# A change to a kernel

A Trainium2 kernel in raw Bass. Each change is traced through the code before it is run; then its result is given, and at the end why.

## The inputs

From the reference program:

~~~python
kernel_name = 'mk_cond_resid_d2_seqx_r2_a05498'
_drawn_inputs = setup_inputs
def setup_inputs(seed: int=0):
    np.random.seed(seed)
    _w = jnp.asarray
    def _rec_inputs():
        import jax
        import jax.numpy as jnp
        _rk = jax.random.key(seed)
        x = -0.000125 + 0.9999 * jax.random.normal(jax.random.fold_in(_rk, 1), (32, 128, 512), jnp.float32)
        _lenS = 128 - jax.random.randint(jax.random.fold_in(_rk, 7), (32,), 0, max(1, 128 // 4) + 1, jnp.int32)
        _lenS2 = 128 - jax.random.randint(jax.random.fold_in(_rk, 8), (32,), 0, max(1, 128 // 4) + 1, jnp.int32)
        cond_1024 = -0.00493535 + 1.00056 * jax.random.normal(jax.random.fold_in(_rk, 11), (32, 512), jnp.float32)
        return (x, cond_1024)
    x, cond_1024 = _rec_inputs()
    def _L0_cond_setup():
        import jax, jax.numpy as jnp
        import numpy as np
        N, T, D, H = (64, 256, 512, 512)
        key = jax.random.key(seed)
        k1, k2, k3, k4 = jax.random.split(key, 4)
        x = jax.random.normal(k1, (N, T, D), dtype=jnp.float32)
        h0 = jax.random.normal(k2, (N, H), dtype=jnp.float32)
        Wx = jax.random.normal(k3, (D, H), dtype=jnp.float32) / np.sqrt(D)
        Wh = jax.random.normal(k4, (H, H), dtype=jnp.float32) / np.sqrt(H)
        b = jnp.zeros((H,), dtype=jnp.float32)
        return {'x': x, 'h0': h0, 'Wx': Wx, 'Wh': Wh, 'b': b}
    _L0_cond_all = _L0_cond_setup()
    _L0_cond_in = {k: v for k, v in _L0_cond_all.items() if k in ('Wx', 'Wh', 'b')}
    del _L0_cond_all
    def _L1_cond_setup():
        import jax, jax.numpy as jnp
        import numpy as np
        import math
        N, T, D, H = (64, 256, 512, 512)
        key = jax.random.key(seed)
        k1, k2, k3, k4 = jax.random.split(key, 4)
        x = jax.random.normal(k1, (N, T, D), dtype=jnp.float32)
        h0 = jax.random.normal(k2, (N, H), dtype=jnp.float32)
        Wx = jax.random.normal(k3, (D, 4 * H), dtype=jnp.float32) / math.sqrt(D)
        Wh = jax.random.normal(k4, (H, 4 * H), dtype=jnp.float32) / math.sqrt(H)
        b = jnp.zeros((4 * H,), dtype=jnp.float32)
        return {'x': x, 'h0': h0, 'Wx': Wx, 'Wh': Wh, 'b': b}
    _L1_cond_all = _L1_cond_setup()
    _L1_cond_in = {k: v for k, v in _L1_cond_all.items() if k in ('Wx', 'Wh', 'b')}
    del _L1_cond_all
    return {'x': x, 'cond_1024': cond_1024, 'L0_cond_Wx': _L0_cond_in['Wx'], 'L0_cond_Wh': _L0_cond_in['Wh'], 'L0_cond_b': _L0_cond_in['b'], 'L1_cond_Wx': _L1_cond_in['Wx'], 'L1_cond_Wh': _L1_cond_in['Wh'], 'L1_cond_b': _L1_cond_in['b']}
def setup_inputs(seed=0):
    import zlib
    import numpy as np
    out = dict(_drawn_inputs(seed))
    spreads = {'L0_cond_b': (0.0, 0.1), 'L1_cond_b': (0.0, 0.295)}
    factors = {}
    for name, (base, spread) in spreads.items():
        noise = np.random.default_rng([zlib.crc32(name.encode()), seed]).standard_normal(out[name].shape)
        drawn = base * np.exp(spread * noise) if base else spread * noise
        out[name] = jnp.asarray(drawn.astype(out[name].dtype))
    for name, factor in factors.items():
        out[name] = (out[name] * factor).astype(out[name].dtype)
    return out
~~~

## The kernel

This version passes the check below. Lines that stand in the diff are not repeated here, as marked.

~~~python
from contextlib import ExitStack
import concourse.bass as bass
from concourse import mybir
ALU = mybir.AluOpType
ACT = mybir.ActivationFunctionType
F32 = mybir.dt.float32
F32R = mybir.dt.float32r
F16 = mybir.dt.float16
I32 = mybir.dt.int32
P = 128
TG = 4
DMA = 16
LAG_GROUPS = 3
LAG = LAG_GROUPS * TG
NX = 10
def rnn_lstm_kernel(nc, x, h0, WxR, WhR, bR, WxL, WhL, bL, out):
    B, T, D = x.shape
    H = WhR.shape[0]
    J = H // P
    G = WhL.shape[1] // H
    GH = G * H
    GU = G * P
    NG = T // TG
    assert D == H and B * J == P and TG * B == P and J == TG and GU == 512 and B == 32
    ctx = ExitStack()
    with ctx:
        def sb(name, shape, dt=F32):
            return ctx.enter_context(nc.sbuf_tensor(name, shape, dt))
        def bank(name):
            return ctx.enter_context(nc.psum_tensor(name, [P, 512], F32))
        def sem(name):
            return ctx.enter_context(nc.semaphore(name))
        whl_raw = [sb(f"whl_raw{k}", [P, GH]) for k in range(J)]
        wxl_raw = [sb(f"wxl_raw{k}", [P, GH]) for k in range(J)]
        whl = [[sb(f"whl_hi{k}", [P, GH], F16) for k in range(J)], [sb(f"whl_lo{k}", [P, GH], F16) for k in range(J)]]
        wxl = [[sb(f"wxl_hi{k}", [P, GH], F16) for k in range(J)], [sb(f"wxl_lo{k}", [P, GH], F16) for k in range(J)]]
        wxr_hi = sb("wxr_hi", [P, J, H], F32R)
        wxr_lo = sb("wxr_lo", [P, J, H], F32R)
        whr = sb("whr", [P, J, H])
        wxr_raw = wxl_raw[J - 1]
        bias_l = sb("bias_l", [P, GU])
        bias_r = sb("bias_r", [P, P])
        xb = [sb(f"xb{i}", [P, TG, P]) for i in range(NX)]
        xT = sb("xT", [P, J, TG, B])
        xT_hi = [sb(f"xT_hi{i}", [P, J, P], F32R) for i in range(2)]
        xT_lo = [sb(f"xT_lo{i}", [P, J, P], F32R) for i in range(2)]
        yT = sb("yT", [P, J, TG, B])
        yT_hi = [sb(f"yT_hi{i}", [P, J, TG, B], F16) for i in range(2)]
        yT_lo = [sb(f"yT_lo{i}", [P, J, TG, B], F16) for i in range(2)]
        xr = [sb(f"xr{i}", [P, TG, P]) for i in range(2)]
        h0n = sb("h0n", [P, P])
        h0T = sb("h0T", [P, P])
        pre_r = sb("pre_r", [P, P])
        h_r = [sb(f"h_r{i}", [P, P]) for i in range(2)]
        hT_r = sb("hT_r", [P, J, B])
        pre_l = sb("pre_l", [P, GU])
        gates = sb("gates", [P, GU])
        fc = sb("fc", [P, P])
        ig = sb("ig", [P, P])
# ... lines 60 to 70 stand in the diff
        w_scale = sb("w_scale", [P, 2])
        w_unit = sb("w_unit", [P, 1])
# ... lines 73 to 87 stand in the diff
        s_whl = [sem(f"whl_loaded{k}") for k in range(J)]
        s_wxl = [sem(f"wxl_loaded{k}") for k in range(J)]
        x_in = [sem(f"x_loaded{i}") for i in range(NX)]
        c_zero = sem("c_zeroed")
        h0_turned = sem("h0_turned")
# ... lines 93 to 99 stand in the diff
        w_split = [sem("whl_split"), sem("wxl_split")]
        w_split_pool = [sem("whl_split_pool"), sem("wxl_split_pool")]
        x_turned = sem("x_turned")
# ... lines 103 to 109 stand in the diff
        xr_done = sem("xr_row_done")
        rnn_mm = sem("rnn_product")
        rnn_pre = sem("rnn_preactivation")
        rnn_h = sem("rnn_h")
        rnn_hT = sem("rnn_h_turned")
        y_done = sem("y_step")
        y_turned = sem("y_turned")
        y_high = sem("y_high")
        y_split = sem("y_split")
        xl_mm = sem("xl_product")
        lstm_mm = sem("lstm_product")
        lstm_pre = sem("lstm_preactivation")
        lstm_act = sem("lstm_activation")
# ... lines 123 to 146 stand in the diff
            if value > 0:
                eng.wait_ge(s, value)
        def group(step):
            return step // TG, step % TG
# ... lines 151 to 209 stand in the diff
                nc.gpsimd.tensor_tensor(xb[g % NX][:, t, :], xb[g % NX][:, t, :], h_l[s % 2][:, :], ALU.add).then_inc(out_done, 1)
            def add_y(r):
                g, t = group(r)
                if t == 0:
                    x_loaded(pool, g)
                    pool.wait_ge(x_turned, g + 1)
                    pool.wait_ge(x_peaked, g + 1)
                pool.wait_ge(rnn_h, r + 1)
                nc.gpsimd.tensor_tensor(xb[g % NX][:, t, :], xb[g % NX][:, t, :], h_r[r % 2][:, :], ALU.add).then_inc(y_done, 1)
# ... lines 219 to 243 stand in the diff
                    add_out(k - LAG)
                if 0 <= k < T:
# ... lines 246 to 265 stand in the diff
                nc.scalar.activation(xT_hi[g % 2][:, :, :].rearrange("p k m -> p (k m)"),
# ... lines 267 to 277 stand in the diff
                wait(act, rnn_pre, r - 2 * TG + 1)
                for j in range(J):
                    done = nc.scalar.activation(xr[g % 2][quarter(j), t, :], ps_xr[g % 2][quarter(t), j * P:(j + 1) * P], ACT.Copy)
                done.then_inc(xr_out, 1)
            def weight_high(of, k):
                act.wait_ge(w_step[of], W_STEPS)
                factor = w_scale[:, of:of + 1]
                if k in SCALED_FOR_POOL:
                    nc.scalar.activation(raw[of][k][:, :], raw[of][k][:, :], ACT.Copy, scale=factor).then_inc(w_scaled, 1)
                    act.wait_ge(w_scaled, 2 * of + SCALED_FOR_POOL.index(k) + 1)
                    factor = 1.0
                nc.scalar.activation(split[of][0][k][:, :], raw[of][k][:, :], ACT.Copy, scale=factor).then_inc(w_high[of], 1)
            def gate_values(s):
                act.wait_ge(lstm_pre, 2 * s + 1)
                nc.scalar.activation(gates[:, 0:2 * P], pre_l[:, 0:2 * P], ACT.Sigmoid).then_inc(lstm_act, 1)
                act.wait_ge(lstm_pre, 2 * s + 2)
                nc.scalar.activation(gates[:, 3 * P:GU], pre_l[:, 3 * P:GU], ACT.Tanh).then_inc(lstm_act, 1)
                nc.scalar.activation(gates[:, 2 * P:3 * P], pre_l[:, 2 * P:3 * P], ACT.Sigmoid).then_inc(lstm_act, 1)
            def cell_tanh(s):
                act.wait_ge(lstm_c, s + 1)
                nc.scalar.activation(tanh_c[:, :], c[:, :], ACT.Tanh).then_inc(lstm_act, 1)
            def rnn_tanh(r):
                act.wait_ge(rnn_pre, r + 1)
                wait(act, y_done, r - 1)
                nc.scalar.activation(h_r[r % 2][:, :], pre_r[:, :], ACT.Tanh).then_inc(rnn_h, 1)
# ... lines 303 to 310 stand in the diff
                if 0 <= k < T:
                    rnn_tanh(k)
                if 0 <= k + 2 < T:
                    row_out(k + 2)
                if t == 0 and 0 <= n + 2 < NG:
                    x_hi(n + 2)
                if t == 1 and 0 <= n + 1 - LAG_GROUPS < NG:
                    y_hi(n + 1 - LAG_GROUPS)
                for of, chunk in W_HIGH_AT.get(k, []):
                    weight_high(of, chunk)
        @block.vector
# ... lines 322 to 337 stand in the diff
                wait(dve, x_split, g)
                nc.vector.transpose(xT[:, :, :, :].rearrange("p k t b -> p t k b"),
                                    xb[g % NX][:, :, :].rearrange("p t (k b) -> p t k b", k=J)).then_inc(x_turned, 1)
            def x_lo(g):
                dve.wait_ge(x_high, g + 1)
                nc.vector.tensor_tensor(xT_lo[g % 2][:, :, :].rearrange("p k m -> p (k m)"),
                                        xT[:, :, :, :].rearrange("p k t b -> p (k t b)"),
                                        xT_hi[g % 2][:, :, :].rearrange("p k m -> p (k m)").bitcast(F32),
                                        ALU.subtract).then_inc(x_split, 1)
            def peak_of_x(g):
                x_loaded(dve, g)
                nc.vector.tensor_reduce(peaks[:, X_PEAK + g:X_PEAK + g + 1], xb[g % NX][:, :, :].rearrange("p t u -> p (t u)"),
                                        mybir.AxisListType.X, ALU.max, apply_absolute_value=True).then_inc(x_peaked, 1)
            def turn_y(g):
                dve.wait_ge(y_done, TG * (g + 1))
                wait(dve, y_split, g)
                nc.vector.transpose(yT[:, :, :, :].rearrange("p k t b -> p t k b"),
                                    xb[g % NX][:, :, :].rearrange("p t (k b) -> p t k b", k=J)).then_inc(y_turned, 1)
            def y_lo(g):
# ... lines 357 to 369 stand in the diff
                nc.vector.tensor_scalar(w_power[:, col].bitcast(I32), w_peak[:, col].bitcast(I32), 0x7F800000, None,
                                        ALU.bitwise_and).then_inc(done, 1)
                dve.wait_ge(done, 3)
                nc.vector.tensor_scalar(w_inverse[:, col], w_power[:, col], 2.0 ** -14, None, ALU.mult).then_inc(done, 1)
                dve.wait_ge(done, 4)
                nc.vector.reciprocal(w_scale[:, col], w_inverse[:, col]).then_inc(done, 1)
                dve.wait_ge(done, 5)
                if of == OF_X:
                    dve.wait_ge(w_step[OF_H], W_STEPS)
# ... lines 379 to 416 stand in the diff
                    dve.wait_ge(s_bias_l, DMA * J)
                dve.wait_ge(lstm_mm, s + 1)
                for half in (0, 1):
                    cols = slice(half * 2 * P, (half + 1) * 2 * P)
                    nc.vector.scalar_tensor_tensor(out=pre_l[:, cols], in0=ps_l[s % 2][:, cols], scalar=unscale[:, g:g + 1],
                                                   in1=bias_l[:, cols], op0=ALU.mult, op1=ALU.add).then_inc(lstm_pre, 1)
                dve.wait_ge(lstm_act, 4 * s + 1)
                if s == 0:
                    dve.wait_ge(c_zero, 1)
                wait(dve, lstm_c, s)
                nc.vector.tensor_tensor(fc[:, :], gates[:, P:2 * P], c[:, :], ALU.mult).then_inc(lstm_fc, 1)
                dve.wait_ge(lstm_act, 4 * s + 2)
                nc.vector.tensor_tensor(ig[:, :], gates[:, 0:P], gates[:, 3 * P:GU], ALU.mult).then_inc(lstm_fc, 1)
                dve.wait_ge(lstm_fc, 2 * s + 2)
# ... lines 431 to 444 stand in the diff
                dve.wait_ge(rnn_mm, r + 1)
                nc.vector.tensor_tensor(pre_r[:, :], ps_r[:, 0:P], xr[g % 2][:, t, :], ALU.add).then_inc(rnn_pre, 1)
            def rnn_turn(r):
                dve.wait_ge(rnn_h, r + 1)
                nc.vector.transpose(hT_r[:, :, :].rearrange("p k b -> p (k b)"), h_r[r % 2][:, :]).then_inc(rnn_hT, 1)
            for k in range(FIRST, END):
                n, t = k // TG, k % TG
                if k == FIRST:
                    start_state()
                if 0 <= k - LAG < T:
                    cell(k - LAG)
                if 0 <= k < T:
                    rnn_add(k)
                if 0 <= k - LAG < T:
                    hidden(k - LAG)
                if 0 <= k < T - 1:
                    rnn_turn(k)
                for i in MAX_AT.get(k, []):
# ... lines 463 to 473 stand in the diff
                    y_lo(n + 1 - LAG_GROUPS)
                if t == 3 and 0 <= n + 3 < NG:
                    turn_x(n + 3)
# ... lines 477 to 488 stand in the diff
        def _(pe):
            def gate_slice(w, j):
                return w[:, :].rearrange("p (g j u) -> p j g u", j=J, u=P)[:, j, :, :]
            def recurrent_l(s):
# ... lines 493 to 502 stand in the diff
                                                    gate_slice(whl[w_part][k], j), start=False,
                                                    stop=(h_part == 1 and k == J - 1))
                last.then_inc(lstm_mm, 1)
            def recurrent_r(r):
                if r == 0:
                    pe.wait_ge(s_whr, DMA * J)
                pe.wait_ge(rnn_hT, r + 1)
                for k in range(J):
                    for j in range(J):
                        last = nc.tensor.matmul(ps_r[quarter(j), 0:P], hT_r[:, k, :], whr[:, k, j * P:(j + 1) * P],
                                                start=(k == 0), stop=(k == J - 1))
                last.then_inc(rnn_mm, 1)
            def product_l(s):
                g, t = group(s)
                if s == 0:
                    pe.wait_ge(w_split[OF_X], len([0 for v in W_LOW_AT.values() if v[0][0] == OF_X]))
                    pe.wait_ge(w_split_pool[OF_X], len(SCALED_FOR_POOL))
                if t == 0:
                    pe.wait_ge(y_split, g + 1)
                wait(pe, lstm_pre, 2 * (s - 1))
                for y_part, w_part in ((0, 0), (0, 1), (1, 0)):
                    for k in range(J):
                        for j in range(J):
                            last = nc.tensor.matmul(ps_l[s % 2][quarter(j), :], (yT_hi, yT_lo)[y_part][g % 2][:, k, t, :],
# ... lines 527 to 553 stand in the diff
    import concourse.bacc as bacc
    from concourse.bass_utils import run_bass_kernel_spmd
    nc = bacc.Bacc("TRN2", target_bir_lowering=False, num_devices=1)
    arrays, args = {}, []
    for name in _INS:
        a = np.ascontiguousarray(inputs[name])
        arrays[f"in_{name}"] = a
        args.append(nc.dram_tensor(f"in_{name}", a.shape, mybir.dt.from_np(a.dtype), kind="ExternalInput").ap())
    shape = inputs["x"].shape
    out = nc.dram_tensor("out_0", shape, F32, kind="ExternalOutput").ap()
    rnn_lstm_kernel(nc, *args, out)
    r = run_bass_kernel_spmd(nc, [arrays], core_ids=[0])
    return r.results[0]["out_0"]
~~~

## The check

Each version is built for the chip and then run in the instruction-level simulator with its race detector on. The run must end, and the outputs must be finite and agree with the reference within bounds. A version can fail by a data race, a semaphore race, a deadlock, NaN or inf, wrong values, a read of memory that it has not written, or a refusal by the build. The simulator fills memory that was never written with NaN and refuses most reads of bytes that still belong to an earlier tile.

## Change 1, to the kernel above

~~~diff
--- before.py
+++ after.py
@@ -60,11 +60,15 @@
         c = sb("c", [P, P])
         tanh_c = sb("tanh_c", [P, P])
         h_l = [sb(f"h_l{i}", [P, P]) for i in range(2)]
-        hT_l = sb("hT_l", [P, P])
+        h_hi = sb("h_hi", [P, P], F16)
+        h_lo = sb("h_lo", [P, P], F16)
         hT_hi = sb("hT_hi", [P, J, B], F16)
         hT_lo = sb("hT_lo", [P, J, B], F16)
         peaks = sb("peaks", [P, 9 + NG])
-        peaks_all = sb("peaks_all", [P, 9 + NG])
+        peak_col = sb("peak_col", [P, 1])
+        peak_diag = sb("peak_diag", [P, 8])
+        ident = sb("ident", [P, P])
+        ones = sb("ones", [P, P])
         w_peak = sb("w_peak", [P, 2])
         w_power = sb("w_power", [P, 2])
         w_inverse = sb("w_inverse", [P, 2])
@@ -73,15 +77,16 @@
         g_bound = sb("g_bound", [P, NG])
         g_power = sb("g_power", [P, NG])
         unscale = sb("unscale", [P, NG])
-        g_inverse = sb("g_inverse", [P, NG, 2])
-        g_scale = sb("g_scale", [P, NG, 2])
+        g_inverse = sb("g_inverse", [P, 2, NG])
+        g_scale = sb("g_scale", [P, 2, NG])
         OF_H, OF_X = 0, 1
         H0_PEAK, X_PEAK = 8, 9
         ps_l = [bank("ps_l0"), bank("ps_l1")]
         ps_r = bank("ps_r")
         ps_xr = [bank("ps_xr0"), bank("ps_xr1")]
+        ps_pk = bank("ps_pk")
         s_h0 = sem("h0_loaded")
-        s_wxr = sem("wxr_loaded")
+        s_wxr = [sem(f"wxr_loaded{k}") for k in range(J)]
         s_whr = sem("whr_loaded")
         s_bias_r = sem("bias_r_loaded")
         s_bias_l = sem("bias_l_loaded")
@@ -93,7 +98,13 @@
         wxr_high = sem("wxr_high")
         wxr_split = sem("wxr_split")
         w_peaked = sem("weights_peaked")
-        w_peaked_all = sem("weights_peaked_all")
+        ident_zero = sem("ident_zeroed")
+        ident_done = sem("ident_done")
+        ones_done = sem("ones_done")
+        peaks_T = sem("peaks_turned")
+        peaks_col = sem("peaks_of_columns")
+        peaks_diag = sem("peaks_on_diagonal")
+        peaks_all = sem("peaks_of_all_partitions")
         w_step = [sem("whl_scale_step"), sem("wxl_scale_step")]
         w_scaled = sem("weights_scaled")
         w_high = [sem("whl_high"), sem("wxl_high")]
@@ -103,7 +114,6 @@
         x_high = sem("x_high")
         x_split = sem("x_split")
         x_peaked = sem("x_peaked")
-        x_peaked_all = sem("x_peaked_all")
         scale_step = sem("scale_step")
         xr_mm = sem("xr_product")
         xr_out = sem("xr_row_out")
@@ -123,24 +133,28 @@
         lstm_fc = sem("lstm_products_of_c")
         lstm_c = sem("lstm_c")
         lstm_h = sem("lstm_h")
-        lstm_hT = sem("lstm_h_turned")
-        lstm_hi = sem("lstm_hT_high")
-        lstm_lo = sem("lstm_hT_low")
+        lstm_hi = sem("lstm_h_high")
+        lstm_lo = sem("lstm_h_low")
+        lstm_hT_hi = sem("lstm_hT_high")
+        lstm_hT_lo = sem("lstm_hT_low")
         out_done = sem("out_step")
         stored = sem("out_stored")
         FIRST, END = -9, T + LAG
-        W_HALVES = 2
-        MAX_AT = {1: [0], 2: [1], 3: [2], 4: [3], 5: [4], 6: [5], 7: [6], 8: [7]}
-        SCALE_AT = {OF_H: LAG - 7, OF_X: LAG - 4}
-        W_LOW_AT = {LAG - 6: [(OF_H, 0)], LAG - 5: [(OF_H, 1)], LAG - 2: [(OF_X, 0)], LAG - 1: [(OF_X, 1)]}
-        W_LOW_ON_POOL = {LAG - 6: [(OF_H, 2)], LAG - 5: [(OF_H, 3)], LAG - 2: [(OF_X, 2)], LAG - 1: [(OF_X, 3)]}
-        W_HIGH_AT = {LAG - 7: [(OF_H, 0), (OF_H, 2)], LAG - 6: [(OF_H, 1), (OF_H, 3)],
-                     LAG - 3: [(OF_X, 0), (OF_X, 2)], LAG - 2: [(OF_X, 1), (OF_X, 3)]}
-        ORDER = [0, 2, 1, 3]
+        MAX_AT = {0: [0], 1: [1], 2: [2], 3: [3], 4: [4], 5: [5], 6: [6], 8: [7]}
+        SCALE_AT = {OF_H: 4, OF_X: 8}
+        W_LOW_AT = {5: [(OF_H, 0)], 6: [(OF_H, 1)], 9: [(OF_X, 0)], 10: [(OF_X, 1)]}
+        W_LOW_ON_POOL = {5: [(OF_H, 2)], 6: [(OF_H, 3)], 9: [(OF_X, 2)], 10: [(OF_X, 3)]}
+        W_HIGH_AT = {4: [(OF_H, 2), (OF_H, 0)], 5: [(OF_H, 3), (OF_H, 1)],
+                     8: [(OF_X, 2), (OF_X, 0)], 9: [(OF_X, 3), (OF_X, 1)]}
+        ORDER = [2, 0, 3, 1]
         SCALED_FOR_POOL = (2, 3)
-        H0_AT = LAG - 2
+        H0_AT = 10
         W_STEPS = 5
-        G_STEPS = 5
+        XG = 4
+        X_PEAKS_AT = 8
+        X_STEPS = 6
+        EXCHANGE = {OF_H: 0, OF_X: 1}
+        EXCHANGE_X = 2
         raw = [whl_raw, wxl_raw]
         split = [whl, wxl]
         def wait(eng, s, value):
@@ -151,59 +165,56 @@
         def sliced_dram(t, first):
             v = t.rearrange("b t (j u) -> j b t u", j=J)
             return [v[j, :, first:first + TG, :] for j in range(J)]
-        def turned_rows(w, j):
-            return w[j * P:(j + 1) * P, :].rearrange("(k l) n -> l k n", l=B)
+        def chunk_rows(w, k):
+            return w.rearrange("(j k l) n -> k j l n", j=J, k=J)[k]
         def quarter(j):
             return slice(j * B, (j + 1) * B)
         def x_loaded(eng, g):
             eng.wait_ge(x_in[g % NX], DMA * J * (g // NX + 1))
         block = ctx.enter_context(nc.Block())
+        def load_x(eng, g):
+            for j, src in enumerate(sliced_dram(x, g * TG)):
+                eng.dma_start(xb[g % NX][quarter(j), :, :], src).then_inc(x_in[g % NX], DMA)
         @block.sync
         def _(sp):
-            def load_x(g):
-                for j, src in enumerate(sliced_dram(x, g * TG)):
-                    sp.dma_start(xb[g % NX][quarter(j), :, :], src).then_inc(x_in[g % NX], DMA)
             def load_chunk(dst, w, k, loaded):
-                for j in range(J):
-                    sp.dma_start(dst[quarter(j), :], w[j * P + k * B:j * P + (k + 1) * B, :]).then_inc(loaded, DMA)
-            for j in range(J):
-                sp.dma_start(h0n[quarter(j), :], h0[:, j * P:(j + 1) * P]).then_inc(s_h0, DMA)
-            load_x(0)
-            for j in range(J):
-                sp.dma_start(wxr_raw[quarter(j), :].rearrange("p (k n) -> p k n", k=J), turned_rows(WxR, j)).then_inc(s_wxr, DMA)
-            for j in range(J):
-                sp.dma_start(bias_r[quarter(j), :], bass.AP(tensor=bR.tensor, offset=j * P, ap=[[0, B], [1, P]])).then_inc(s_bias_r, DMA)
-            load_x(1)
-            for j in range(J):
-                sp.dma_start(whr[quarter(j), :, :], turned_rows(WhR, j)).then_inc(s_whr, DMA)
-            load_x(2)
-            load_chunk(whl_raw[0], WhL, 0, s_whl[0])
-            load_chunk(whl_raw[1], WhL, 1, s_whl[1])
-            load_x(3)
-            load_chunk(whl_raw[2], WhL, 2, s_whl[2])
-            load_chunk(whl_raw[3], WhL, 3, s_whl[3])
-            load_x(4)
-            load_chunk(wxl_raw[0], WxL, 0, s_wxl[0])
-            load_chunk(wxl_raw[1], WxL, 1, s_wxl[1])
-            load_chunk(wxl_raw[2], WxL, 2, s_wxl[2])
-            load_x(5)
-            sp.wait_ge(wxr_split, W_HALVES)
-            load_chunk(wxl_raw[3], WxL, 3, s_wxl[3])
+                sp.dma_start(dst, chunk_rows(w, k)).then_inc(loaded, DMA)
+            for k in range(J):
+                load_chunk(wxr_raw[:, k * H:(k + 1) * H], WxR, k, s_wxr[k])
+            for k in range(J):
+                load_chunk(whr[:, k, :], WhR, k, s_whr)
+            load_chunk(whl_raw[0][:, :], WhL, 0, s_whl[0])
+            load_chunk(whl_raw[1][:, :], WhL, 1, s_whl[1])
+            load_x(sp, 2)
+            load_chunk(whl_raw[2][:, :], WhL, 2, s_whl[2])
+            load_chunk(whl_raw[3][:, :], WhL, 3, s_whl[3])
+            load_x(sp, 3)
+            load_chunk(wxl_raw[0][:, :], WxL, 0, s_wxl[0])
+            load_chunk(wxl_raw[1][:, :], WxL, 1, s_wxl[1])
+            load_x(sp, 4)
+            load_chunk(wxl_raw[2][:, :], WxL, 2, s_wxl[2])
+            sp.wait_ge(wxr_split, J)
+            load_chunk(wxl_raw[3][:, :], WxL, 3, s_wxl[3])
             for j in range(J):
                 sp.dma_start(bias_l[quarter(j), :].rearrange("p (g u) -> p g u", g=G),
                              bass.AP(tensor=bL.tensor, offset=j * P, ap=[[0, B], [H, G], [1, P]])).then_inc(s_bias_l, DMA)
-            for g in range(6, NX):
-                load_x(g)
+            for g in range(5, NX):
+                load_x(sp, g)
             for g in range(NG):
                 sp.wait_ge(out_done, TG * (g + 1))
                 for j, dst in enumerate(sliced_dram(out, g * TG)):
                     sp.dma_start(dst, xb[g % NX][quarter(j), :, :]).then_inc(stored, DMA)
                 if g + NX < NG:
                     sp.wait_ge(stored, DMA * J * (g + 1))
-                    load_x(g + NX)
+                    load_x(sp, g + NX)
             sp.wait_ge(stored, DMA * J * NG)
         @block.gpsimd
         def _(pool):
+            nc.gpsimd.memset(ident[:, :], 0.0).then_inc(ident_zero, 1)
+            pool.wait_ge(ident_zero, 1)
+            nc.gpsimd.affine_select(out=ident[:, :], in_=ident[:, :], compare_op=ALU.not_equal, fill=1.0, base=0,
+                                    pattern=[[-1, P]], channel_multiplier=1).then_inc(ident_done, 1)
+            nc.gpsimd.memset(ones[:, :], 1.0).then_inc(ones_done, 1)
             def add_out(s):
                 g, t = group(s)
                 pool.wait_ge(lstm_h, s + 1)
@@ -219,25 +230,13 @@
             def add_bias(r):
                 g, t = group(r)
                 if r == 0:
-                    pool.wait_ge(s_bias_r, DMA * J)
+                    pool.wait_ge(s_bias_r, DMA)
                 pool.wait_ge(xr_out, r + 1)
                 nc.gpsimd.tensor_tensor(xr[g % 2][:, t, :], xr[g % 2][:, t, :], bias_r[:, :], ALU.add).then_inc(xr_done, 1)
             def weight_low(of, k):
                 pool.wait_ge(w_high[of], ORDER.index(k) + 1)
                 nc.gpsimd.tensor_tensor(split[of][1][k][:, :], raw[of][k][:, :], split[of][0][k][:, :],
                                         ALU.subtract).then_inc(w_split_pool[of], 1)
-            def weight_peaks(of):
-                pool.wait_ge(w_peaked, J * (of + 1) + 1)
-                cols = slice(J * of, J * (of + 1))
-                nc.gpsimd.partition_all_reduce(peaks_all[:, cols], peaks[:, cols], P,
-                                               bass.bass_isa.ReduceOp.max).then_inc(w_peaked_all, 1)
-            def group_peak(g):
-                pool.wait_ge(x_peaked, g + 1)
-                if g == 0:
-                    pool.wait_ge(w_peaked, 1)
-                cols = slice(X_PEAK - 1 if g == 0 else X_PEAK + g, X_PEAK + g + 1)
-                nc.gpsimd.partition_all_reduce(peaks_all[:, cols], peaks[:, cols], P,
-                                               bass.bass_isa.ReduceOp.max).then_inc(x_peaked_all, 1)
             for k in range(FIRST, END):
                 n, t = k // TG, k % TG
                 if 0 <= k - LAG < T:
@@ -246,20 +245,17 @@
                     add_y(k)
                 if 0 <= k + 2 < T:
                     add_bias(k + 2)
-                if t == 0 and 0 <= n + 1 < NG:
-                    group_peak(n + 1)
-                for of, at in SCALE_AT.items():
-                    if k == at:
-                        weight_peaks(of)
                 for of, chunk in W_LOW_ON_POOL.get(k, []):
                     weight_low(of, chunk)
         @block.scalar
         def _(act):
-            def split_wxr(half):
-                cols = slice(half * GH // 2, (half + 1) * GH // 2)
-                act.wait_ge(s_wxr, DMA * J)
-                nc.scalar.activation(wxr_hi[:, :, :].rearrange("p k n -> p (k n)")[:, cols], wxr_raw[:, cols],
-                                     ACT.Copy).then_inc(wxr_high, 1)
+            act.dma_start(h0n[:, :], h0.rearrange("b (j u) -> j b u", j=J)).then_inc(s_h0, DMA)
+            load_x(act, 0)
+            act.dma_start(bias_r[:, :], bass.AP(tensor=bR.tensor, offset=0, ap=[[P, J], [0, B], [1, P]])).then_inc(s_bias_r, DMA)
+            load_x(act, 1)
+            def split_wxr(k):
+                act.wait_ge(s_wxr[k], DMA)
+                nc.scalar.activation(wxr_hi[:, k, :], wxr_raw[:, k * H:(k + 1) * H], ACT.Copy).then_inc(wxr_high, 1)
             def x_hi(g):
                 act.wait_ge(x_turned, g + 1)
                 wait(act, xr_mm, g - 1)
@@ -267,11 +263,11 @@
                                      xT[:, :, :, :].rearrange("p k t b -> p (k t b)"), ACT.Copy).then_inc(x_high, 1)
             def y_hi(g):
                 act.wait_ge(y_turned, g + 1)
-                act.wait_ge(scale_step, G_STEPS * (g + 1))
+                act.wait_ge(scale_step, X_STEPS * (g // XG + 1))
                 wait(act, xl_mm, TG * (g - 1))
                 nc.scalar.activation(yT_hi[g % 2][:, :, :, :].rearrange("p k t b -> p (k t b)"),
                                      yT[:, :, :, :].rearrange("p k t b -> p (k t b)"), ACT.Copy,
-                                     scale=g_scale[:, g, OF_X:OF_X + 1]).then_inc(y_high, 1)
+                                     scale=g_scale[:, OF_X, g:g + 1]).then_inc(y_high, 1)
             def row_out(r):
                 g, t = group(r)
                 act.wait_ge(xr_mm, g + 1)
@@ -303,8 +299,8 @@
             for k in range(FIRST, END):
                 n, t = k // TG, k % TG
                 if k == FIRST + 1:
-                    split_wxr(0)
-                    split_wxr(1)
+                    for chunk in range(J):
+                        split_wxr(chunk)
                 if 0 <= k - LAG < T:
                     gate_values(k - LAG)
                     cell_tanh(k - LAG)
@@ -322,16 +318,14 @@
         def _(dve):
             nc.vector.memset(c[:, :], 0.0).then_inc(c_zero, 1)
             def start_state():
-                dve.wait_ge(s_h0, DMA * J)
+                dve.wait_ge(s_h0, DMA)
                 nc.vector.transpose(hT_r[:, :, :].rearrange("p k b -> p (k b)"), h0n[:, :]).then_inc(rnn_hT, 1)
                 nc.vector.tensor_reduce(peaks[:, H0_PEAK:H0_PEAK + 1], h0n[:, :], mybir.AxisListType.X, ALU.max,
                                         apply_absolute_value=True).then_inc(w_peaked, 1)
                 nc.vector.transpose(h0T[:, :], h0n[:, :]).then_inc(h0_turned, 1)
-            def split_wxr(half):
-                cols = slice(half * GH // 2, (half + 1) * GH // 2)
-                dve.wait_ge(wxr_high, half + 1)
-                nc.vector.tensor_tensor(wxr_lo[:, :, :].rearrange("p k n -> p (k n)")[:, cols], wxr_raw[:, cols],
-                                        wxr_hi[:, :, :].rearrange("p k n -> p (k n)")[:, cols].bitcast(F32),
+            def split_wxr(k):
+                dve.wait_ge(wxr_high, k + 1)
+                nc.vector.tensor_tensor(wxr_lo[:, k, :], wxr_raw[:, k * H:(k + 1) * H], wxr_hi[:, k, :].bitcast(F32),
                                         ALU.subtract).then_inc(wxr_split, 1)
             def turn_x(g):
                 x_loaded(dve, g)
@@ -357,13 +351,20 @@
                 dve.wait_ge(y_high, g + 1)
                 nc.vector.scalar_tensor_tensor(out=yT_lo[g % 2][:, :, :, :].rearrange("p k t b -> p (k t b)"),
                                                in0=yT[:, :, :, :].rearrange("p k t b -> p (k t b)"),
-                                               scalar=g_scale[:, g, OF_X:OF_X + 1],
+                                               scalar=g_scale[:, OF_X, g:g + 1],
                                                in1=yT_hi[g % 2][:, :, :, :].rearrange("p k t b -> p (k t b)"),
                                                op0=ALU.mult, op1=ALU.subtract).then_inc(y_split, 1)
+            def spread(exchange, n):
+                dve.wait_ge(peaks_T, exchange + 1)
+                nc.vector.tensor_reduce(peak_col[0:n, :], ps_pk[0:n, 0:P], mybir.AxisListType.X, ALU.max).then_inc(peaks_col, 1)
+                dve.wait_ge(peaks_col, exchange + 1)
+                if exchange == 0:
+                    dve.wait_ge(ident_done, 1)
+                nc.vector.tensor_scalar(peak_diag[0:n, 0:n], ident[0:n, 0:n], peak_col[0:n, :], None, ALU.mult).then_inc(peaks_diag, 1)
             def weight_scale(of):
                 col, done = slice(of, of + 1), w_step[of]
-                dve.wait_ge(w_peaked_all, of + 1)
-                nc.vector.tensor_reduce(w_peak[:, col], peaks_all[:, J * of:J * (of + 1)], mybir.AxisListType.X, ALU.max).then_inc(done, 1)
+                dve.wait_ge(peaks_all, EXCHANGE[of] + 1)
+                nc.vector.tensor_reduce(w_peak[:, col], ps_pk[:, P:P + J], mybir.AxisListType.X, ALU.max).then_inc(done, 1)
                 dve.wait_ge(done, 1)
                 nc.vector.tensor_scalar(w_peak[:, col], w_peak[:, col], 2.0 ** -60, None, ALU.max).then_inc(done, 1)
                 dve.wait_ge(done, 2)
@@ -379,38 +380,42 @@
                     nc.vector.tensor_scalar(w_unit[:, :], w_inverse[:, 0:1], w_inverse[:, 1:2], 2.0 ** -14, ALU.max,
                                             ALU.mult).then_inc(done, 1)
                     dve.wait_ge(done, W_STEPS + 1)
-            def group_scale(g):
-                col, done = slice(g, g + 1), scale_step
-                dve.wait_ge(x_peaked_all, g + 1)
-                other = peaks_all[:, H0_PEAK:H0_PEAK + 1] if g == 0 else 1.0
-                nc.vector.tensor_scalar(g_bound[:, col], peaks_all[:, X_PEAK + g:X_PEAK + g + 1], 1.0, other, ALU.add,
+            def x_scale(m):
+                cols, done = slice(m * XG, (m + 1) * XG), scale_step
+                dve.wait_ge(peaks_all, EXCHANGE_X + m + 1)
+                first = P + 1 if m == 0 else P
+                other = ps_pk[:, P:P + 1] if m == 0 else 1.0
+                nc.vector.tensor_scalar(g_bound[:, cols], ps_pk[:, first:first + XG], 1.0, other, ALU.add,
                                         ALU.max).then_inc(done, 1)
-                dve.wait_ge(done, G_STEPS * g + 1)
-                nc.vector.tensor_scalar(g_power[:, col].bitcast(I32), g_bound[:, col].bitcast(I32), 0x7F800000, None,
+                dve.wait_ge(done, X_STEPS * m + 1)
+                nc.vector.tensor_scalar(g_power[:, cols].bitcast(I32), g_bound[:, cols].bitcast(I32), 0x7F800000, None,
                                         ALU.bitwise_and).then_inc(done, 1)
-                dve.wait_ge(done, G_STEPS * g + 2)
-                nc.vector.tensor_scalar(unscale[:, col], g_power[:, col], w_unit[:, :], None, ALU.mult).then_inc(done, 1)
-                dve.wait_ge(done, G_STEPS * g + 3)
-                nc.vector.tensor_scalar(g_inverse[:, g, :], w_scale[:, :], unscale[:, col], None, ALU.mult).then_inc(done, 1)
-                dve.wait_ge(done, G_STEPS * g + 4)
-                nc.vector.reciprocal(g_scale[:, g, :], g_inverse[:, g, :]).then_inc(done, 1)
+                dve.wait_ge(done, X_STEPS * m + 2)
+                nc.vector.tensor_scalar(unscale[:, cols], g_power[:, cols], w_unit[:, :], None, ALU.mult).then_inc(done, 1)
+                dve.wait_ge(done, X_STEPS * m + 3)
+                nc.vector.tensor_scalar(g_inverse[:, 0, cols], unscale[:, cols], w_scale[:, 0:1], None, ALU.mult).then_inc(done, 1)
+                nc.vector.tensor_scalar(g_inverse[:, 1, cols], unscale[:, cols], w_scale[:, 1:2], None, ALU.mult).then_inc(done, 1)
+                dve.wait_ge(done, X_STEPS * m + 5)
+                nc.vector.reciprocal(g_scale[:, :, cols], g_inverse[:, :, cols]).then_inc(done, 1)
             def weight_low(of, k):
                 dve.wait_ge(w_high[of], ORDER.index(k) + 1)
                 nc.vector.scalar_tensor_tensor(out=split[of][1][k][:, :], in0=raw[of][k][:, :], scalar=w_scale[:, of:of + 1],
                                                in1=split[of][0][k][:, :], op0=ALU.mult, op1=ALU.subtract).then_inc(w_split[of], 1)
             def weight_peak(i):
                 of, k = i // J, i % J
-                dve.wait_ge((s_whl, s_wxl)[of][k], DMA * J)
+                dve.wait_ge((s_whl, s_wxl)[of][k], DMA)
                 nc.vector.tensor_reduce(peaks[:, i:i + 1], raw[of][k][:, :], mybir.AxisListType.X, ALU.max,
                                         apply_absolute_value=True).then_inc(w_peaked, 1)
-            def split_hT(src, g, count):
-                factor = g_scale[:, g, OF_H:OF_H + 1]
-                nc.vector.tensor_scalar(hT_hi[:, :, :].rearrange("p k b -> p (k b)"), src[:, :], factor, None,
-                                        ALU.mult).then_inc(lstm_hi, 1)
-                dve.wait_ge(lstm_hi, count)
-                nc.vector.scalar_tensor_tensor(out=hT_lo[:, :, :].rearrange("p k b -> p (k b)"), in0=src[:, :], scalar=factor,
+            def split_h0():
+                factor = g_scale[:, OF_H, 0:1]
+                dve.wait_ge(h0_turned, 1)
+                dve.wait_ge(scale_step, X_STEPS)
+                nc.vector.tensor_scalar(hT_hi[:, :, :].rearrange("p k b -> p (k b)"), h0T[:, :], factor, None,
+                                        ALU.mult).then_inc(lstm_hT_hi, 1)
+                dve.wait_ge(lstm_hT_hi, 1)
+                nc.vector.scalar_tensor_tensor(out=hT_lo[:, :, :].rearrange("p k b -> p (k b)"), in0=h0T[:, :], scalar=factor,
                                                in1=hT_hi[:, :, :].rearrange("p k b -> p (k b)"),
-                                               op0=ALU.mult, op1=ALU.subtract).then_inc(lstm_lo, 1)
+                                               op0=ALU.mult, op1=ALU.subtract).then_inc(lstm_hT_lo, 1)
             def cell(s):
                 g, t = group(s)
                 if s == 0:
@@ -431,14 +436,23 @@
                 nc.vector.tensor_tensor(c[:, :], fc[:, :], ig[:, :], ALU.add).then_inc(lstm_c, 1)
             def hidden(s):
                 dve.wait_ge(lstm_act, 4 * s + 4)
+                if s + 1 < T:
+                    g = (s + 1) // TG
+                    factor = g_scale[:, OF_H, g:g + 1]
+                    wait(dve, lstm_hT_hi, s + 1)
+                    nc.vector.scalar_tensor_tensor(out=h_hi[:, :], in0=gates[:, 2 * P:3 * P], scalar=factor, in1=tanh_c[:, :],
+                                                   op0=ALU.mult, op1=ALU.mult).then_inc(lstm_hi, 1)
+                    dve.wait_ge(lstm_hi, s + 1)
+                    nc.vector.transpose(hT_hi[:, :, :].rearrange("p k b -> p (k b)"), h_hi[:, :]).then_inc(lstm_hT_hi, 1)
                 wait(dve, out_done, s - 1)
                 nc.vector.tensor_tensor(h_l[s % 2][:, :], gates[:, 2 * P:3 * P], tanh_c[:, :], ALU.mult).then_inc(lstm_h, 1)
                 if s + 1 < T:
                     dve.wait_ge(lstm_h, s + 1)
+                    wait(dve, lstm_hT_lo, s + 1)
+                    nc.vector.scalar_tensor_tensor(out=h_lo[:, :], in0=h_l[s % 2][:, :], scalar=factor, in1=h_hi[:, :],
+                                                   op0=ALU.mult, op1=ALU.subtract).then_inc(lstm_lo, 1)
                     dve.wait_ge(lstm_lo, s + 1)
-                    nc.vector.transpose(hT_l[:, :], h_l[s % 2][:, :]).then_inc(lstm_hT, 1)
-                    dve.wait_ge(lstm_hT, s + 1)
-                    split_hT(hT_l, (s + 1) // TG, s + 2)
+                    nc.vector.transpose(hT_lo[:, :, :].rearrange("p k b -> p (k b)"), h_lo[:, :]).then_inc(lstm_hT_lo, 1)
             def rnn_add(r):
                 g, t = group(r)
                 dve.wait_ge(xr_done, r + 1)
@@ -463,11 +477,15 @@
                     weight_peak(i)
                 for of, at in SCALE_AT.items():
                     if k == at:
+                        spread(EXCHANGE[of], J)
                         weight_scale(of)
+                m, after = divmod(k - X_PEAKS_AT, XG * TG)
+                if after == 0 and 0 <= m < NG // XG:
+                    spread(EXCHANGE_X + m, XG + 1 if m == 0 else XG)
+                if after == 1 and 0 <= m < NG // XG:
+                    x_scale(m)
                 if t == 0 and 0 <= n + 1 - LAG_GROUPS < NG:
                     turn_y(n + 1 - LAG_GROUPS)
-                if t == 1 and 0 <= n + 1 - LAG_GROUPS < NG:
-                    group_scale(n + 1 - LAG_GROUPS)
                 if t == 1 and 0 <= n + 2 < NG:
                     x_lo(n + 2)
                 if t == 2 and 0 <= n + 1 - LAG_GROUPS < NG:
@@ -477,12 +495,10 @@
                 if t == 3 and 0 <= n + 2 < NG:
                     peak_of_x(n + 2)
                 if k == FIRST + 2:
-                    split_wxr(0)
-                    split_wxr(1)
+                    for chunk in range(J):
+                        split_wxr(chunk)
                 if k == H0_AT:
-                    dve.wait_ge(h0_turned, 1)
-                    dve.wait_ge(scale_step, G_STEPS)
-                    split_hT(h0T, 0, 1)
+                    split_h0()
                 for of, chunk in W_LOW_AT.get(k, []):
                     weight_low(of, chunk)
         @block.tensor
@@ -493,10 +509,10 @@
                 if s == 0:
                     pe.wait_ge(w_split[OF_H], len([0 for v in W_LOW_AT.values() if v[0][0] == OF_H]))
                     pe.wait_ge(w_split_pool[OF_H], len(SCALED_FOR_POOL))
-                pe.wait_ge(lstm_hi, s + 1)
+                pe.wait_ge(lstm_hT_hi, s + 1)
                 for h_part, w_part in ((0, 0), (0, 1), (1, 0)):
                     if h_part == 1:
-                        pe.wait_ge(lstm_lo, s + 1)
+                        pe.wait_ge(lstm_hT_lo, s + 1)
                     for k in range(J):
                         for j in range(J):
                             last = nc.tensor.matmul(ps_l[s % 2][quarter(j), :], (hT_hi, hT_lo)[h_part][:, k, :],
@@ -527,27 +543,51 @@
                                                     gate_slice(wxl[w_part][k], j), start=(y_part == w_part == 0 and k == 0),
                                                     stop=False)
                 last.then_inc(xl_mm, 1)
-            def product_r(g, k):
-                if g == 0 and k == 0:
-                    pe.wait_ge(wxr_split, W_HALVES)
-                if k == 0:
-                    pe.wait_ge(x_split, g + 1)
-                    wait(pe, xr_out, TG * (g - 1))
-                ps, hi, lo = ps_xr[g % 2][:, :], xT_hi[g % 2][:, k, :], xT_lo[g % 2][:, k, :]
-                nc.tensor.matmul(ps, hi, wxr_hi[:, k, :], start=(k == 0), stop=False)
-                nc.tensor.matmul(ps, hi, wxr_lo[:, k, :], start=False, stop=False)
-                last = nc.tensor.matmul(ps, lo, wxr_hi[:, k, :], start=False, stop=(k == J - 1))
-                if k == J - 1:
-                    last.then_inc(xr_mm, 1)
+            def product_r(g):
+                pe.wait_ge(x_split, g + 1)
+                wait(pe, xr_out, TG * (g - 1))
+                ps = ps_xr[g % 2][:, :]
+                for k in range(J):
+                    if g == 0:
+                        pe.wait_ge(wxr_split, k + 1)
+                    hi, lo = xT_hi[g % 2][:, k, :], xT_lo[g % 2][:, k, :]
+                    nc.tensor.matmul(ps, hi, wxr_hi[:, k, :], start=(k == 0), stop=False)
+                    nc.tensor.matmul(ps, hi, wxr_lo[:, k, :], start=False, stop=False)
+                    last = nc.tensor.matmul(ps, lo, wxr_hi[:, k, :], start=False, stop=(k == J - 1))
+                last.then_inc(xr_mm, 1)
+            def turn_peaks(exchange, cols):
+                if exchange == 0:
+                    pe.wait_ge(ident_done, 1)
+                nc.tensor.matmul(ps_pk[0:cols.stop - cols.start, 0:P], peaks[:, cols], ident[:, :], start=True,
+                                 stop=True).then_inc(peaks_T, 1)
+            def spread_peaks(exchange, n):
+                if exchange == 0:
+                    pe.wait_ge(ones_done, 1)
+                pe.wait_ge(peaks_diag, exchange + 1)
+                nc.tensor.matmul(ps_pk[:, P:P + n], ones[0:n, :], peak_diag[0:n, 0:n], start=True, stop=True).then_inc(peaks_all, 1)
             for k in range(FIRST, END):
+                n, t = k // TG, k % TG
                 if 0 <= k - LAG < T:
                     recurrent_l(k - LAG)
                 if 0 <= k < T:
                     recurrent_r(k)
+                m, after = divmod(k - X_PEAKS_AT, XG * TG)
+                x_cols = slice(X_PEAK - 1 if m == 0 else X_PEAK + m * XG, X_PEAK + (m + 1) * XG)
+                for of, at in SCALE_AT.items():
+                    if k == at:
+                        pe.wait_ge(w_peaked, J * (of + 1) + 1)
+                        turn_peaks(EXCHANGE[of], slice(J * of, J * (of + 1)))
+                        spread_peaks(EXCHANGE[of], J)
+                if after == 0 and 0 <= m < NG // XG:
+                    pe.wait_ge(x_peaked, XG * (m + 1))
+                    wait(pe, scale_step, X_STEPS * m)
+                    turn_peaks(EXCHANGE_X + m, x_cols)
+                if after == 1 and 0 <= m < NG // XG:
+                    spread_peaks(EXCHANGE_X + m, x_cols.stop - x_cols.start)
                 if 0 <= k - LAG + 1 < T:
                     product_l(k - LAG + 1)
-                if 0 <= k + 6 < T:
-                    product_r(*group(k + 6))
+                if t == 0 and 0 <= n + 1 < NG:
+                    product_r(n + 1)
 _INS = ["x", "cond_1024", "L0_cond_Wx", "L0_cond_Wh", "L0_cond_b", "L1_cond_Wx", "L1_cond_Wh", "L1_cond_b"]
 def kernel(**inputs):
     import numpy as np
~~~

### Trace

1. Hunks in order.
- Buffers: `hT_l` and `peaks_all` go; `h_hi`, `h_lo`, `peak_col`, `peak_diag`, `ident`, `ones` come; `g_inverse`/`g_scale` become `[P, 2, NG]`; new bank `ps_pk`; `s_wxr` becomes a list.
- Semaphores: the partition all-reduce semaphores go; `peaks_T`, `peaks_col`, `peaks_diag`, `peaks_all`, the ident/ones ones and `lstm_hT_hi/lo` come.
- Schedule tables are rewritten; `XG = 4`, `X_STEPS = 6`.
- Loads: one DMA per weight chunk; h0, x0, bias_r and x1 move to the scalar queue.
- Pool: builds `ident` and `ones`, loses its reductions.
- ACT and DVE: `split_wxr` per chunk; DVE gains `spread`, `x_scale`, `split_h0`, a new `hidden`.
- PE: `product_r` takes a whole group; `turn_peaks` and `spread_peaks` are new.

2. Loads. `chunk_rows` gives w row j*128 + k*32 + l at partition j*32 + l, the same as the old quarter loads. Each `s_whl[k]`, `s_wxl[k]`, `s_wxr[k]` gets 16 and its reader waits `DMA`. `s_whr` takes four chunks and is awaited at `DMA * J`. h0 and bias_r are one DMA each, awaited at 16. `x_in[0]` and `x_in[1]` still get 64 per load. The destination is 2-D and the source 3-D with equal element counts; the Trainium skill does not say how the builder compares those shapes, so this remains a residual risk.

3. Weight split. `ORDER = [2, 0, 3, 1]` matches `W_HIGH_AT`: 2, 0 at k=4 and 3, 1 at k=5. `w_scaled` follows 2 then 3. Pool's chunk 2 waits 1, DVE's chunk 0 waits 2. Two DVE and two Pool low parts per matrix agree with the PE waits.

4. `product_r`. At k=-4, n+1=0: `x_split` 1 comes from `x_lo(0)` at k=-7, `wxr_split` also from k=-7. Row 0 leaves at k=-2. Middle: k=4n runs group n+1 and waits `xr_out` 4n, met by `row_out(4n-1)` at k=4n-3. Last: group 31 at k=120. The `xT_hi` slot is guarded by `xr_mm`. No cycle.

5. Exchange 0, k=4. PE waits `w_peaked` 5: h0 plus chunks 0 to 3 at k=0..3. `turn_peaks` writes `ps_pk[0:4, 0:128]`. DVE waits `peaks_T` 1, reduces, waits `peaks_col` 1, writes `peak_diag`. PE waits `peaks_diag` 1, which follows the completed PSUM read, and writes `ps_pk[:, 128:132]`. DVE waits `peaks_all` 1 and reads those columns. `ident` and `ones` have their waits (`ident_done`, `ones_done`).
Operands: one fp32 PSUM tensor input per DVE instruction, starting at partition 0. In `x_scale` the second PSUM operand is a pointer scalar, and pointer scalars do not count.

6. Exchange 1, k=8. Can PE's next `turn_peaks` overtake the DVE read in `weight_scale(OF_H)`? PE waits `w_peaked` 9; the ninth comes from `weight_peak(7)` at k=8, which DVE issues after `dve.wait_ge(done, 1)` on that read. Ordered. `peak_diag` is likewise rewritten only after DVE saw `peaks_all` 1.

7. Exchange 2, also k=8. `SCALE_AT[OF_X] = 8` and `X_PEAKS_AT = 8`, so PE runs in one trip:
`spread_peaks(1, 4)`, whose matmul raises `peaks_all` to 2; then the `after == 0`, m=0 branch:
`pe.wait_ge(x_peaked, XG * (m + 1))`
`wait(pe, scale_step, X_STEPS * m)`
`turn_peaks(EXCHANGE_X + m, x_cols)`.
The second wait has value 0, and `wait` issues only `if value > 0`. The first wants 4; `peak_of_x(3)` supplied it at k=7 on DVE (n=1, t=3, n+2=3). So neither wait postdates anything of k=8.
The turn writes `ps_pk[0:5, 0:128]`.

8. What does DVE do then? `weight_scale(OF_X)` waits `peaks_all` 2 and issues `nc.vector.tensor_reduce(w_peak[:, col], ps_pk[:, P:P + J], ...)`, reading columns 128..131 on all 128 partitions. Its completion raises `w_step[OF_X]` to 1. Does PE wait for that? On the printed lines no PE wait names `w_step`. `peaks_diag` 2 precedes the read, and `peaks_diag` 3 is waited on only at k=9, after the turn. So the exchange-2 matmul and this read have no order between them.

9. Do they touch the same memory? The columns are disjoint (0..127 against 128..131), so no byte is shared. But both lie in one 2 KiB bank, `ps_pk` being `[P, 512]` fp32, and in quadrant 0. The Trainium skill's PSUM page says a TensorE write beside a VectorE read in one bank × quadrant raises `PSUM_COLLISION` even at disjoint columns, and that guarding must be by bank × quadrant, not address. The timing favours overlap: the turn is queued straight behind the matmul that releases DVE.

10. Later exchanges. m=1, k=24: PE waits `scale_step` 6, after `x_scale(0)` at k=9 read the bank. m=7, k=120: waits 42; x peaks reach 32 at k=119. These are ordered, as is the k=9 spread by `peaks_diag` 3. Only exchange 2 has the gap, because the previous bank reader there is `weight_scale`, not `x_scale`, and no PE wait before the turn covers that read.

11. `scale_step` consumers. `x_scale(m)` makes six increments: 1, 1, 1, 2, 1, with waits at 1, 2, 3 and 5. `y_hi(0)` at k=9 waits 6 and DVE reaches it without needing `y_hi` first. `y_hi(4)` at k=25 waits 12, from `x_scale(1)` at k=25. `split_h0` at k=10 waits 6. The new `[P, 2, NG]` indexing is consistent across consumers.

12. `hidden`. `split_h0` raises `lstm_hT_hi` and `lstm_hT_lo` to 1; step s=0 waits 1, then raises to 2; `recurrent_l(s)` waits s+1. Rewriting `hT_hi` follows `cell(s)`'s wait on `lstm_mm` s+1, so PE has finished reading. At s=127 the transposes are skipped. `h_lo` is h*factor - h_hi, turned in 32×32 blocks: the same split as before, only before the turn.

13. Forecast. Values, counts and progress close on every other path. The one unclosed place is k=8, where `turn_peaks(2)` writes bank `ps_pk` with no wait on `weight_scale(OF_X)`'s read of it. It is a bank conflict rather than a byte overlap, so a purely address-based detector would let it by; with bank conflicts counted, the run should stop there as a data race.

Verdict before the run: it fails with a data race (chance of passing: 24 in 100).

### Result

The version failed with a data race.

~~~text
PsumBankConflict: PSUM bank conflict (core 0): DVE READ(ps_pk) and the earlier PE WRITE(ps_pk) both use PSUM bank 5, partitions 0-31, and nothing orders them: the earlier instruction is PE instruction #185 and engine DVE is only synchronized with PE instructions through #184.
Prior Instruction I-7794 :  PE Matmult wait:S[x_peaked]>=4 out=[dt.float32@ps_pk_set:[[512, 5], [1, 128]]] in=[dt.float32@ident_set:[[128, 128], [1, 128]], dt.float32@peaks_set+8:[[41, 128], [1, 5]]] start_tensor_calc=True stop_tensor_calc=True tile_size=(128, 32) tile_position=(0, 0)  update:S[peaks_turned]++1
Current Instruction I-3690 : DVE TensorReduce wait:S[peaks_of_all_partitions]>=2 out=[dt.float32@w_peak_set+1:[[2, 128], [1, 1]]] in=[dt.float32@ps_pk_set+128:[[512, 128], [1, 4]]] op=AluOpType.max axis=AxisListType.X  update:S[wxl_scale_step]++1
~~~

## Trying a fix

Steps 7 to 9 found it: PE #185, waiting only on `x_peaked` 4, is `turn_peaks(2)`; the DVE TensorReduce is `weight_scale(OF_X)`, sharing bank 5, partitions 0-31. PE must wait for that read's `w_step[OF_X]` increment before the m = 0 turn.

~~~diff
--- before.py
+++ after.py
@@ -581,4 +581,6 @@
                 if after == 0 and 0 <= m < NG // XG:
                     pe.wait_ge(x_peaked, XG * (m + 1))
+                    if m == 0:
+                        pe.wait_ge(w_step[OF_X], 1)
                     wait(pe, scale_step, X_STEPS * m)
                     turn_peaks(EXCHANGE_X + m, x_cols)
~~~

The first `w_step[OF_X]` increment marks the bank read complete, so the turn follows it. DVE needs only `peaks_all` 2 for that read, which PE has already issued, so no cycle forms. Later increments on this semaphore follow DVE's own wait at 1, so the new count does not race. Later exchanges keep their `scale_step` wait. The remaining risk is a fault after k=8 that the stop hid, in `x_scale` or `hidden`. Chance of passing: 85 in 100.

The patched version passed the check.

The run confirms that one wait closes the conflict and that no fault past k=8 was hidden by the stop; the patched version was not run on a chip. It cures the fault: the awaited increment is that of the read itself. It gives up the overlap of that read with the first x turn and with the PE work queued behind the turn. Turning the peaks into a bank of their own would be another place; six of eight are printed.

## Why change 1 failed

The rule comes from the message and from the Trainium skill's PSUM page: two engines that use one bank × quadrant must be ordered, even at disjoint columns. Before the change the peaks of all partitions came from Pool's `partition_all_reduce` into `peaks_all` in SBUF, so the peaks used no PSUM bank.

By that page an overlap on a chip raises `PSUM_COLLISION` and colliding reads mostly return wrong data, here the weight peak. Change 1 was not run on a chip.

The trace in hindsight. The forecast was right, and steps 7 to 9 decided it. Recounted and as written: the turn on 5 partitions, the scale waits 6 at k=24 and 42 at k=120. Step 10's "Only exchange 2 has the gap" holds: exchange 1 waits `w_peaked` 9, later ones wait for `x_scale`, and the patched version passed with a wait added for exchange 2 alone.

The result settles step 13's doubt, since the checker counts bank conflicts. It also settles the residual risk of step 2, since the builder accepted the DMA shapes.

To carry over. When two engines use one PSUM bank, even in disjoint columns, check that each access is ordered, directly or through other waits, against the other engine's reads and writes of that bank and quadrant, above all on trips where two schedule entries coincide and a `value > 0` guard drops the first wait.
